# Down-projection scale broadcast moved to a DRAM round trip, activation prefetch and FFN lead-in rescheduled, constant loads moved to the scalar queue

A Trainium2 kernel in raw Bass for eight cores, reviewed for correctness before it was run.

## The reference

~~~python
import numpy as np
import jax
import jax.numpy as jnp
def _softmax(x, axis=-1):
    return jax.nn.softmax(x, axis=axis)
def _gelu(x):
    return jax.nn.gelu(x, approximate=True)
def _silu(x):
    return jax.nn.silu(x)
def _sigmoid(x):
    return jax.nn.sigmoid(x)
def _layernorm(x, axis=-1, eps=1e-5):
    m = jnp.mean(x, axis=axis, keepdims=True)
    v = jnp.var(x, axis=axis, keepdims=True)
    return (x - m) / jnp.sqrt(v + eps)
def _scatter_add(tgt, idx, src, axis=0):
    return tgt.at[idx].add(src)
def _segment_sum(src, seg, n):
    return jax.ops.segment_sum(src, seg, n)
kernel_name = 'mk_prb_d1_jaxref_1024_896dfb'
def setup_inputs(seed: int = 0):
    np.random.seed(seed)
    _w = jnp.asarray
    def _L0_attn_setup():
        import jax, jax.numpy as jnp
        import numpy as np
        D_MODEL = 1024
        B, S = (4, 4096)
        def _linear_scan(x_scan, a):
            def combine(l, r):
                al, xl = l
                ar, xr = r
                return (al * ar, ar * xl + xr)
            _, h = jax.lax.associative_scan(combine, (a, x_scan), axis=1)
            return h
        key = jax.random.key(seed)
        ks = jax.random.split(key, 4)
        scale = 1.0 / np.sqrt(D_MODEL)
        return {'x': jax.random.normal(ks[0], (B, S, D_MODEL), dtype=jnp.float32), 'Wg': jax.random.normal(ks[1], (D_MODEL, D_MODEL), dtype=jnp.float32) * scale, 'bg': jnp.zeros((D_MODEL,), dtype=jnp.float32), 'Wv': jax.random.normal(ks[2], (D_MODEL, D_MODEL), dtype=jnp.float32) * scale, 'bv': jnp.zeros((D_MODEL,), dtype=jnp.float32), 'Wd': jax.random.normal(ks[3], (D_MODEL, D_MODEL), dtype=jnp.float32) * scale, 'bd': jnp.ones((D_MODEL,), dtype=jnp.float32)}
    _L0_attn_in = _L0_attn_setup()
    def _L0_ffn_setup():
        import jax, jax.numpy as jnp
        import numpy as np
        HIDDEN = 1024
        INNER = 4096
        def _weight_quant(w):
            scale = 1.0 / jnp.clip(jnp.mean(jnp.abs(w)), 1e-05)
            wq = jnp.clip(jnp.round(w * scale), -1.0, 1.0) / scale
            return w + jax.lax.stop_gradient(wq - w)
        def _act_quant(x):
            scale = 127.0 / jnp.clip(jnp.max(jnp.abs(x), axis=-1, keepdims=True), 1e-05)
            xq = jnp.clip(jnp.round(x * scale), -128.0, 127.0) / scale
            return x + jax.lax.stop_gradient(xq - x)
        def _bitlinear(x, w):
            return jnp.einsum('bsi,oi->bso', _act_quant(x), _weight_quant(w))
        key = jax.random.key(seed)
        k0, k1, k2, k3 = jax.random.split(key, 4)
        x = jax.random.normal(k0, (4, 2048, HIDDEN), dtype=jnp.float32)
        w_gate = jax.random.normal(k1, (INNER, HIDDEN), dtype=jnp.float32) / np.sqrt(HIDDEN)
        w_up = jax.random.normal(k2, (INNER, HIDDEN), dtype=jnp.float32) / np.sqrt(HIDDEN)
        w_down = jax.random.normal(k3, (HIDDEN, INNER), dtype=jnp.float32) / np.sqrt(INNER)
        return {'x': x, 'w_gate': w_gate, 'w_up': w_up, 'w_down': w_down}
    _L0_ffn_in = _L0_ffn_setup()
    _d = {
        "L0_attn_x": _L0_attn_in["x"],
        "L0_attn_Wg": _L0_attn_in["Wg"],
        "L0_attn_bg": _L0_attn_in["bg"],
        "L0_attn_Wv": _L0_attn_in["Wv"],
        "L0_attn_bv": _L0_attn_in["bv"],
        "L0_attn_Wd": _L0_attn_in["Wd"],
        "L0_attn_bd": _L0_attn_in["bd"],
        "L0_ffn_w_gate": _L0_ffn_in["w_gate"],
        "L0_ffn_w_up": _L0_ffn_in["w_up"],
        "L0_ffn_w_down": _L0_ffn_in["w_down"],
    }
    _x0 = _d["L0_attn_x"]
    _d["L0_attn_x"] = jax.random.normal(jax.random.fold_in(jax.random.key(seed), 1), (8, 4096, 1024), dtype=_x0.dtype)
    del _x0
    return _d
def reference(L0_attn_x, L0_attn_Wg, L0_attn_bg, L0_attn_Wv, L0_attn_bv, L0_attn_Wd, L0_attn_bd, L0_ffn_w_gate, L0_ffn_w_up, L0_ffn_w_down):
    def _L0_attn_ref(x, Wg, bg, Wv, bv, Wd, bd):
        import jax, jax.numpy as jnp
        import numpy as np
        D_MODEL = 1024
        B, S = (4, 4096)
        def _linear_scan(x_scan, a):
            def combine(l, r):
                al, xl = l
                ar, xr = r
                return (al * ar, ar * xl + xr)
            _, h = jax.lax.associative_scan(combine, (a, x_scan), axis=1)
            return h
        g = jnp.einsum('bsd,de->bse', x, Wg) + bg
        v = jnp.einsum('bsd,de->bse', x, Wv) + bv
        d = jnp.einsum('bsd,de->bse', x, Wd) + bd
        x_scan = jax.nn.sigmoid(g) * jnp.tanh(v)
        a = 0.001 + 0.998 * jax.nn.sigmoid(d)
        return _linear_scan(x_scan, a)
    def _L0_ffn_ref(x, w_gate, w_up, w_down):
        import jax, jax.numpy as jnp
        import numpy as np
        HIDDEN = 1024
        INNER = 4096
        def _weight_quant(w):
            scale = 1.0 / jnp.clip(jnp.mean(jnp.abs(w)), 1e-05)
            wq = jnp.clip(jnp.round(w * scale), -1.0, 1.0) / scale
            return w + jax.lax.stop_gradient(wq - w)
        def _act_quant(x):
            scale = 127.0 / jnp.clip(jnp.max(jnp.abs(x), axis=-1, keepdims=True), 1e-05)
            xq = jnp.clip(jnp.round(x * scale), -128.0, 127.0) / scale
            return x + jax.lax.stop_gradient(xq - x)
        def _bitlinear(x, w):
            return jnp.einsum('bsi,oi->bso', _act_quant(x), _weight_quant(w))
        gate = jax.nn.silu(_bitlinear(x, w_gate))
        up = _bitlinear(x, w_up)
        return _bitlinear(gate * up, w_down)
    x = L0_attn_x
    xn = _layernorm(x, axis=-1)
    x = x + _L0_attn_ref(xn, L0_attn_Wg, L0_attn_bg, L0_attn_Wv, L0_attn_bv, L0_attn_Wd, L0_attn_bd) + _L0_ffn_ref(xn, L0_ffn_w_gate, L0_ffn_w_up, L0_ffn_w_down)
    return x
~~~

## The kernel before

This version passed the check below.

~~~python
import numpy as np
import concourse.bass as bass
import concourse.mybir as mybir
from concourse.bass_utils import run_bass_kernel_spmd
from contextlib import ExitStack
F32 = mybir.dt.float32
BF16 = mybir.dt.bfloat16
FP8 = mybir.dt.float8e4
I32 = mybir.dt.int32
AF = mybir.ActivationFunctionType
OP = mybir.AluOpType
AX = mybir.AxisListType
MAGIC = 12582912.0
RSQRT_SEED = 1597463007.0
T_TOK = 4096
D = 1024
INNER = 4096
TB = 512
NB = T_TOK // TB
NT = T_TOK // 128
EPS = 1e-5
SB0 = 16512
A0 = SB0
B0 = A0 + 32768
C0 = B0 + 32768
D0 = C0 + 32768
E0 = D0 + 65536
class Sem:
    def __init__(self, name):
        self.name = name
        self.h = None
        self.n = 0
class Line:
    def __init__(self, sem):
        self.sem = sem
        self.code = []
        self.passed = {}
    def need(self, toks):
        for tok in toks:
            if tok is None:
                continue
            sem, val = tok
            if self.passed.get(sem.name, 0) < val:
                self.passed[sem.name] = val
                self.code.append(lambda e, _s=sem, _v=val: e.wait_ge(_s.h, _v))
    def do(self, build, *toks):
        self.need(toks)
        sem = self.sem
        sem.n += 1
        self.code.append(lambda e, _b=build, _s=sem: _b(e).then_inc(_s.h, 1))
        return (sem, sem.n)
    def plain(self, build, *toks):
        self.need(toks)
        self.code.append(lambda e, _b=build: _b(e))
    def dma(self, sem, build, *toks):
        self.need(toks)
        sem.n += 16
        self.code.append(lambda e, _b=build, _s=sem: _b(e).then_inc(_s.h, 16))
        return (sem, sem.n)
    def run(self, e):
        for f in self.code:
            f(e)
def build_program():
    nc = bass.Bass("TRN2", target_bir_lowering=False)
    d_x = nc.dram_tensor("x", [T_TOK, D], F32, kind="ExternalInput").ap()
    d_xT = nc.dram_tensor("xT", [NB, 8, 128, TB], F32, kind="ExternalInput").ap()
    d_wa = nc.dram_tensor("wattn", [24, 128, 1024], F32, kind="ExternalInput").ap()
    d_w = [nc.dram_tensor(n, [16, 128, 2048], F32, kind="ExternalInput").ap()
           for n in ("wgate", "wup", "wdown")]
    d_bias = nc.dram_tensor("biasT", [128, 24], F32, kind="ExternalInput").ap()
    d_cst = nc.dram_tensor("consts", [128, 4], F32, kind="ExternalInput").ap()
    d_idf = nc.dram_tensor("identf", [128, 128], F32, kind="ExternalInput").ap()
    d_ones = nc.dram_tensor("ones", [128, 128], F32, kind="ExternalInput").ap()
    d_out = nc.dram_tensor("out", [NB, 8, 128, TB], F32, kind="ExternalOutput").ap()
    d_hT = nc.dram_tensor("scr_hT", [NB, 8, 128, TB], F32, kind="Internal").ap()
    es = ExitStack()
    def at(name, shape, dt, off):
        return nc.alloc_sbuf_tensor_at(name, shape, dt, offset=off)
    with es:
        Wq = [at("Wgq", [128, 16384 * 2], FP8, A0), at("Wuq", [128, 16384 * 2], FP8, B0),
              at("Wdq", [128, 16384 * 2], FP8, C0)]
        wa_stage = [at(f"wast{j}", [128, 1024], F32, C0 + j * 4096) for j in range(8)]
        wq_stage = [at(f"wqst{j}", [128, 2048], F32, C0 + j * 8192) for j in range(4)]
        wq_stage16 = [at(f"wqsh{j}", [128, 2048], BF16, C0 + j * 8192) for j in range(4)]
        wd_stage = [at(f"wdst{j}", [128, 2048], F32, D0 + 32768 + j * 8192) for j in range(4)]
        wd_stage16 = [at(f"wdsh{j}", [128, 2048], BF16, D0 + 32768 + j * 8192) for j in range(4)]
        Wa = at("Wa", [128, 24 * 1024], BF16, D0)
        xnT = [at(f"xnT{j}", [128, 8, TB], BF16, D0 + 49152 + j * 8192) for j in range(2)]
        qT = [at(f"qT{j}", [128, 32, TB], BF16, D0 + j * 32768) for j in range(2)]
        o = E0
        xs_off = [o, o + 4096]
        o += 8192
        tr = [at(f"tr{j}", [128, 1024], BF16, o + j * 2048) for j in range(3)]
        o += 6144
        xqT_off = o
        xqT = [at(f"xqT{j}", [128, 8, 128], BF16, o + j * 2048) for j in range(2)]
        o += 4096
        hx = [at(f"hx{j}", [128, TB], F32, o + j * 2048) for j in range(4)]
        xt = hx[2:4]
        o += 8192
        bc_off = o
        bc = at("bc", [128, TB], F32, o)
        o += 2048
        H_off = o
        H = at("H", [128, INNER], F32, o)
        o += 16384
        xin = [at("xin0", [128, D], F32, xs_off[0]), at("xin1", [128, D], F32, xs_off[1]),
               at("xin2", [128, D], F32, H_off + 8192), at("xin3", [128, D], F32, H_off + 12288)]
        sg = [at("sg0", [128, TB], F32, H_off), at("sg1", [128, TB], F32, H_off + 2048)]
        th = [at("th0", [128, TB], F32, H_off + 4096), at("th1", [128, TB], F32, xqT_off + 2048)]
        sd = [at("sd0", [128, TB], F32, H_off + 6144), at("sd1", [128, TB], F32, bc_off)]
        sm = {"o": o}
        def small(name, cols, dt=F32):
            t = at(name, [128, cols], dt, sm["o"])
            sm["o"] += -(-cols * 4 // 32) * 32
            return t
        idf = small("idf", 128)
        ones = small("ones_sb", 128)
        diag = small("diag", 128)
        bias = small("bias", 24)
        cst = small("cst", 4)
        carry = small("carry", 8)
        mv = at("mv", [128, NT, 2], F32, sm["o"])
        sm["o"] += NT * 8
        rstd = small("rstd", NT)
        bn = at("bn", [128, 4, 12], F32, sm["o"])
        sm["o"] += 192
        ve = small("ve", 4)
        n1 = small("n1", 4)
        n2 = small("n2", 4)
        acc = small("acc", 48)
        wsc = small("wsc", 24)
        dx = small("dx", 4)
        q_s = small("q_s", 16)
        dpall = small("dpall", NT)
        assert sm["o"] <= 229344, sm["o"]
        pb = [nc.alloc_psum_tensor(f"pb{j}", [128, 512], F32) for j in range(8)]
        sems = {}
        def sem(name):
            s = Sem(name)
            s.h = es.enter_context(nc.semaphore(name))
            sems[name] = s
            return s
        G = sem("G")
        pe, dve, act = Line(sem("PE_s")), Line(sem("DVE_s")), Line(sem("ACT_s"))
        sp, pool = Line(None), Line(None)
        XL = [sem(f"XL{j}") for j in range(4)]
        WL = [sem(f"WL{j}") for j in range(8)]
        UL = [sem(f"UL{j}") for j in range(4)]
        DL = [sem(f"DL{j}") for j in range(4)]
        TR = [sem(f"TR{j}") for j in range(3)]
        HS = [sem(f"HS{j}") for j in range(4)]
        HL = [sem(f"HL{j}") for j in range(2)]
        XT = [sem(f"XT{j}") for j in range(2)]
        OS = [sem(f"OS{j}") for j in range(2)]
        C_MAGIC = cst[:, 0:1]
        C_NMAGIC1 = cst[:, 1:2]
        for dst, src in ((cst, d_cst), (bias, d_bias), (idf, d_idf), (ones, d_ones)):
            pool.dma(G, lambda e, o=dst, i=src: e.dma_start(out=o[:], in_=i))
        consts_in = (G, G.n)
        ring = {"n": 0, "free": [None, None, None]}
        def turn(fill, out_ap, *out_free):
            j = ring["n"] % 3
            ring["n"] += 1
            full = fill(tr[j], ring["free"][j])
            tok = sp.dma(TR[j], lambda e, o=out_ap, i=tr[j]: e.dma_start_transpose(o, i[:]),
                         full, *out_free)
            ring["free"][j] = tok
            return tok
        x_free = [None] * 4
        x_full = {}
        xnT_full = {}
        xnT_free = {}
        def load_x(i, j):
            x_full[i] = sp.dma(XL[j], lambda e, o=xin[j], i_=d_x[i * 128:(i + 1) * 128, :]:
                               e.dma_start(out=o[:], in_=i_), x_free[j])
        bn_done = {}
        def stats(i, j):
            t = i % 4
            a = dve.do(lambda e, o=bn[:, t, 0:6], i_=xin[j][:, 0:512]: e.bn_stats(o, i_), x_full[i])
            b = dve.do(lambda e, o=bn[:, t, 6:12], i_=xin[j][:, 512:1024]: e.bn_stats(o, i_))
            bn_done[i] = dve.do(lambda e, o=mv[:, i, :], i_=bn[:, t, :]: e.bn_aggr(o, i_), a, b)
        rstd_done = {}
        def newton(b):
            var4 = mv[:, 4 * b:4 * b + 4, 1]
            y = rstd[:, 4 * b:4 * b + 4]
            yi = y.bitcast(I32)
            t = dve.do(lambda e: e.tensor_scalar(ve[:], var4, EPS, None, OP.add), bn_done[4 * b + 3])
            t = dve.do(lambda e: e.tensor_scalar(n1[:].bitcast(I32), ve[:].bitcast(I32), 1, None, OP.logical_shift_right), t)
            t = dve.do(lambda e: e.tensor_scalar(yi, n1[:].bitcast(I32), -1.0, RSQRT_SEED, OP.mult, OP.add), t)
            for _ in range(3):
                t = dve.do(lambda e: e.tensor_tensor(n1[:], y, y, OP.mult), t)
                t = dve.do(lambda e: e.scalar_tensor_tensor(n2[:], n1[:], -0.5, ve[:], OP.mult, OP.mult), t)
                t = dve.do(lambda e: e.scalar_tensor_tensor(y, n2[:], 1.5, y, OP.add, OP.mult), t)
            rstd_done[b] = t
        def norm(i, j):
            b, t = divmod(i, 4)
            def fill(tile, free):
                tok = dve.do(lambda e, o=tile, i_=xin[j], m=mv[:, i, 0:1], r=rstd[:, i:i + 1]:
                             e.tensor_scalar(o[:], i_[:], m, r, OP.subtract, OP.mult),
                             rstd_done[b], free)
                x_free[j] = tok
                return tok
            tok = turn(fill, xnT[b % 2][:, :, t * 128:(t + 1) * 128], xnT_free.get(b - 2))
            xnT_full.setdefault(b, []).append(tok)
        wa_full = {}
        wa_free = {}
        wa_cast = {}
        def load_wa(t):
            wa_full[t] = sp.dma(WL[t % 8], lambda e, o=wa_stage[t % 8], i_=d_wa[t]:
                                e.dma_start(out=o[:], in_=i_), wa_free.get(t - 8))
        def cast_wa(t):
            m, mat = divmod(t, 3)
            dst, src = Wa[:, t * 1024:(t + 1) * 1024], wa_stage[t % 8]
            if mat == 0 or (mat == 2 and m % 2):
                tok = act.do(lambda e: e.activation(dst, src[:], AF.Copy, bias=0.0, scale=1.0), wa_full[t])
            else:
                tok = dve.do(lambda e: e.tensor_copy(dst, src[:]), wa_full[t])
            wa_free[t] = tok
            wa_cast[t] = tok
        visits = [(0, 0, u) for u in range(16)] + [(1, 0, u) for u in range(16)]
        visits += [(0, 1, u) for u in range(16)] + [(1, 1, u) for u in range(16)]
        visits += [(2, 0, u) for u in range(16)]
        n_c = len(visits)
        visits += [(2, 1, u) for u in range(16)]
        v_full = {}
        v_done = {}
        sc_done = {}
        wq_done = {0: {}, 1: {}, 2: {}}
        abs_done = {}
        def stage_of(v):
            return (wq_stage[v % 4], wq_stage16[v % 4], UL[v % 4]) if v < n_c else \
                (wd_stage[v % 4], wd_stage16[v % 4], DL[v % 4])
        def load_visit(v, *toks):
            mat, _, u = visits[v]
            buf, _, s = stage_of(v)
            free = v_done.get(v - 4) if v != n_c and (v < n_c or v >= n_c + 4) else None
            v_full[v] = sp.dma(s, lambda e: e.dma_start(out=buf[:], in_=d_w[mat][u]), free, *toks)
        def visit(v):
            mat, second, u = visits[v]
            buf, half, _ = stage_of(v)
            c = 8 * mat
            if not second:
                tok = act.do(lambda e, a=acc[:, mat * 16 + u:mat * 16 + u + 1]:
                             e.activation(buf[:], buf[:], AF.Abs, bias=0.0, scale=1.0, accum_out=a), v_full[v])
                v_done[v] = tok
                abs_done[mat] = tok
                return
            dst = Wq[mat][:, u * 2048:(u + 1) * 2048]
            if u % 2 == 0:
                tok = dve.do(lambda e, s=wsc[:, c + 3:c + 4]:
                             e.tensor_scalar(dst, buf[:], s, None, OP.is_lt, saturate=False),
                             v_full[v], sc_done[mat])
                tok = dve.do(lambda e, s=wsc[:, c + 2:c + 3]:
                             e.scalar_tensor_tensor(dst, buf[:], s, dst, OP.is_gt, OP.subtract, saturate=False), tok)
            else:
                tok = act.do(lambda e, s=wsc[:, c:c + 1]:
                             e.activation(buf[:], buf[:], AF.Identity, bias=C_MAGIC, scale=s),
                             v_full[v], sc_done[mat])
                tok = act.do(lambda e: e.activation(half[:], buf[:], AF.Relu, bias=C_NMAGIC1, scale=1.0), tok)
                tok = dve.do(lambda e: e.tensor_scalar(dst, half[:], 2.0, -1.0, OP.min, OP.add, saturate=False), tok)
            v_done[v] = tok
            wq_done[mat][u] = tok
        misc_free = {"t": None}
        def mean_sum(mat):
            return dve.do(lambda e, o=wsc[:, 8 * mat + 5:8 * mat + 6], i=acc[:, mat * 16:mat * 16 + 16]:
                          e.tensor_reduce(o, i, AX.X, OP.add), abs_done[mat])
        def mean_bcast(mat, tok):
            return pe.do(lambda e, r=wsc[:, 8 * mat + 5:8 * mat + 6]:
                         e.matmul(pb[7][:, 0:1], ones[:], r, start=True, stop=True), tok, misc_free["t"])
        def mean_scales(mat, tok):
            c = 8 * mat
            col = [wsc[:, c + k:c + k + 1] for k in range(6)]
            t = dve.do(lambda e: e.tensor_scalar(col[4], pb[7][:, 0:1], 1.0 / (D * INNER), EPS, OP.mult, OP.max), tok)
            misc_free["t"] = t
            t = dve.do(lambda e: e.reciprocal(col[0], col[4]), t)
            t = dve.do(lambda e: e.reciprocal(col[1], col[0]), t)
            t = dve.do(lambda e: e.tensor_scalar(col[2], col[1], 0.5, None, OP.mult), t)
            sc_done[mat] = dve.do(lambda e: e.tensor_scalar(col[3], col[1], -0.5, None, OP.mult), t)
        xq_full = {}
        xq_scale = {}
        xqT_free = {}
        def ffn_x1(i):
            j = i % 2
            x = xin[j]
            s = [q_s[:, k:k + 1] for k in range(4)]
            t = dve.do(lambda e, m=mv[:, i, 0:1], r=rstd[:, i:i + 1]:
                       e.tensor_scalar(x[:], x[:], m, r, OP.subtract, OP.mult), x_full[i])
            t = dve.do(lambda e: e.tensor_reduce(s[0], x[:], AX.X, OP.max, apply_absolute_value=True), t)
            t = dve.do(lambda e: e.tensor_scalar(s[1], s[0], EPS, None, OP.max), t)
            t2 = dve.do(lambda e: e.reciprocal(s[2], s[1]), t)
            ts = dve.do(lambda e: e.tensor_scalar(s[3], s[2], 127.0, None, OP.mult), t2)
            xq_scale[i] = dve.do(lambda e, o=dx[:, 2 * j:2 * j + 1], w=wsc[:, 1:2]:
                                 e.tensor_scalar(o, s[1], 1.0 / 127.0, w, OP.mult, OP.mult),
                                 sc_done[0], silu_done.get(i - 2))
            xq_scale[i] = dve.do(lambda e, o=dx[:, 2 * j + 1:2 * j + 2], w=wsc[:, 9:10]:
                                 e.tensor_scalar(o, s[1], 1.0 / 127.0, w, OP.mult, OP.mult), sc_done[1])
            xq_round[i] = act.do(lambda e: e.activation(x[:], x[:], AF.Identity, bias=C_MAGIC, scale=s[3]), ts)
        xq_round = {}
        silu_done = {}
        def ffn_x2(i):
            j = i % 2
            def fill(tile, free):
                tok = dve.do(lambda e, o=tile: e.tensor_scalar(o[:], xin[j][:], -MAGIC, None, OP.add),
                             xq_round[i], free)
                x_free[j] = tok
                return tok
            xq_full[i] = turn(fill, xqT[j][:], xqT_free.get(i - 2) if i > 1 else scan_done.get(63))
        load_x_order = [(0, j) for j in range(4)]
        for i, j in load_x_order:
            load_x(j, j)
        n_wa = {"n": 0}
        def load_wa_to(n):
            while n_wa["n"] < min(n, 24):
                load_wa(n_wa["n"])
                n_wa["n"] += 1
        load_wa_to(8)
        dve.need([consts_in])
        act.need([consts_in])
        pe.need([consts_in])
        t0 = dve.do(lambda e: e.memset(carry[:], 0.0))
        carry_tok = [t0] * 8
        for j in range(4):
            stats(j, j)
        newton(0)
        for j in range(4):
            norm(j, j)
        for t in range(6):
            cast_wa(t)
        bank_free = [None] * 8
        h_free = [None] * 4
        h_stored = {}
        scan_done = {}
        step_rel = {}
        nv = {"load": 0, "done": 0}
        def loads_to(n):
            while nv["load"] < min(n, n_c):
                v = nv["load"]
                load_visit(v, *([wa_free[16 + 2 * v], wa_free[17 + 2 * v]] if v < 4 else []))
                nv["load"] += 1
        def visits_to(n):
            while nv["done"] < min(n, n_c):
                loads_to(nv["done"] + 1)
                visit(nv["done"])
                nv["done"] += 1
                loads_to(nv["done"] + 4)
        mean_tok = {}
        for b in range(NB):
            for m in range(8):
                s = 8 * b + m
                base = 3 * (s % 2)
                if b == 0:
                    load_wa_to(8 + 3 * (m + 1))
                if m == 0 and b + 1 < NB:
                    for j in range(4):
                        load_x(4 * (b + 1) + j, j)
                if b == NB - 1 and m == 0:
                    load_x(0, 0)
                    load_x(1, 1)
                toks = []
                for mat in range(3):
                    t = 3 * m + mat
                    bank = pb[base + mat]
                    pe.need([bank_free[base + mat]])
                    if m == 0 and mat == 0:
                        pe.need(xnT_full[b])
                    if b == 0:
                        pe.need([wa_cast[t]])
                    for k in range(8):
                        def mm(e, l=Wa[:, t * 1024 + k * 128:t * 1024 + (k + 1) * 128],
                               r=xnT[b % 2][:, k, :], o=bank[:], k=k):
                            return e.matmul(o, l, r, start=(k == 0), stop=(k == 7))
                        if k < 7:
                            pe.plain(mm)
                        else:
                            toks.append(pe.do(mm))
                if m == 7:
                    xnT_free[b] = toks[2]
                p = s % 2
                fr = scan_done.get(s - 2)
                a1 = act.do(lambda e, o=sg[p], i=pb[base], c=bias[:, m:m + 1]:
                            e.activation(o[:], i[:], AF.Sigmoid, bias=c, scale=1.0), toks[0], fr)
                a2 = act.do(lambda e, o=th[p], i=pb[base + 1], c=bias[:, 8 + m:9 + m]:
                            e.activation(o[:], i[:], AF.Tanh, bias=c, scale=1.0), toks[1])
                a3 = act.do(lambda e, o=sd[p], i=pb[base + 2], c=bias[:, 16 + m:17 + m]:
                            e.activation(o[:], i[:], AF.Sigmoid, bias=c, scale=1.0), toks[2])
                bank_free[base], bank_free[base + 1], bank_free[base + 2] = a1, a2, a3
                a4 = act.do(lambda e, o=sd[p]: e.activation(o[:], o[:], AF.Copy, bias=0.001, scale=0.998), a3)
                hj = s % 4
                d1 = dve.do(lambda e, o=sg[p], i=th[p]: e.tensor_tensor(o[:], o[:], i[:], OP.mult), a2)
                d2 = dve.do(lambda e, o=hx[hj], a=sd[p], i=sg[p], c=carry[:, m:m + 1]:
                            e.tensor_tensor_scan(o[:], a[:], i[:], c, OP.mult, OP.add),
                            a4, d1, h_free[hj], carry_tok[m])
                scan_done[s] = d2
                carry_tok[m] = dve.do(lambda e, o=carry[:, m:m + 1], i=hx[hj][:, TB - 1:TB]:
                                      e.tensor_copy(o, i), d2)
                h_free[hj] = h_stored[(b, m)] = sp.dma(
                    HS[hj], lambda e, o=d_hT[b, m], i=hx[hj]: e.dma_start(out=o, in_=i[:]), d2)
                h_free[hj] = h_stored[(b, m)]
                if b == 0 and m < 6:
                    for t in range(3 * (m + 2), 3 * (m + 3)):
                        cast_wa(t)
                if b + 1 < NB:
                    if 1 <= m <= 4:
                        stats(4 * (b + 1) + m - 1, m - 1)
                    if m == 5:
                        newton(b + 1)
                        norm(4 * (b + 1), 0)
                        norm(4 * (b + 1) + 1, 1)
                    if m == 6:
                        norm(4 * (b + 1) + 2, 2)
                        norm(4 * (b + 1) + 3, 3)
                if s == 7:
                    loads_to(4)
                if s >= 8:
                    visits_to((s - 7) * 64 // 54)
                for mat in (0, 1):
                    if mat in abs_done and mat not in mean_tok and nv["done"] >= 16 * (mat + 1):
                        mean_tok[mat] = [s, mean_sum(mat), None]
                    if mat in mean_tok and mat not in sc_done and s == mean_tok[mat][0] + 1:
                        mean_scales(mat, mean_bcast(mat, mean_tok[mat][1]))
                if s == 62:
                    ffn_x1(0)
                if s == 63:
                    ffn_x2(0)
        visits_to(64)
        attn_done = (pe.sem, pe.sem.n)
        h_w = {}
        q_done = {}
        stt_done = {}
        qT_full = {}
        down_done = {}
        ev_done = {}
        bc_tok = {"full": None, "free": None}
        dp_done = {}
        last_scan = scan_done[63]
        def quant_scales(i):
            s = [q_s[:, 4 + k:5 + k] for k in range(8)]
            t = dve.do(lambda e: e.tensor_reduce(s[2], H[:, 3072:4096], AX.X, OP.max, apply_absolute_value=True),
                       stt_done[(i, 7)])
            t = dve.do(lambda e: e.tensor_reduce(s[3], q_s[:, 4:7], AX.X, OP.max), t)
            t = dve.do(lambda e: e.tensor_scalar(s[4], s[3], EPS, None, OP.max), t)
            t2 = dve.do(lambda e: e.reciprocal(s[5], s[4]), t)
            t2 = dve.do(lambda e: e.tensor_scalar(s[6], s[5], 127.0, None, OP.mult), t2)
            dp_done[i] = dve.do(lambda e, o=dpall[:, i:i + 1], w=wsc[:, 17:18]:
                                e.tensor_scalar(o, s[4], 1.0 / 127.0, None, OP.mult), t)
            return t2
        def quant_round(i, pc, tok):
            hp = H[:, pc * 1024:(pc + 1) * 1024]
            q_done[(i, pc, 0)] = act.do(lambda e: e.activation(hp, hp, AF.Identity, bias=C_MAGIC, scale=q_s[:, 10:11]),
                                        tok)
        def quant_turn(i, pc):
            b, t = divmod(i, 4)
            hp = H[:, pc * 1024:(pc + 1) * 1024]
            def fill(tile, free):
                tok = dve.do(lambda e, o=tile: e.tensor_scalar(o[:], hp, -MAGIC, None, OP.add),
                             q_done[(i, pc, 0)], free)
                q_done[(i, pc, 1)] = tok
                return tok
            free = down_done.get((b - 2, 7)) if b >= 2 else (attn_done if b == 0 else v_done[n_c + 15])
            more = [v_done[n_c + k] for k in range(12, 16)] if b == 1 else []
            tok = turn(fill, qT[b % 2][:, pc * 8:(pc + 1) * 8, t * 128:(t + 1) * 128], free, *more)
            qT_full.setdefault(b, []).append(tok)
        def down_scale(i):
            t = dve.do(lambda e, c=dpall[:, i:i + 1], w=wsc[:, 17:18]:
                       e.tensor_scalar(diag[:], idf[:], c, w, OP.mult, OP.mult), dp_done[i], sc_done[2], misc_mm["t"])
            k = i % 4
            misc_mm["t"] = pe.do(lambda e, o=pb[7][:, k * 128:(k + 1) * 128]:
                                 e.matmul(o, ones[:], diag[:], start=True, stop=True), t, misc_free["t"])
            if k == 3:
                bc_tok["full"] = act.do(lambda e: e.activation(bc[:], pb[7][:], AF.Copy, bias=0.0, scale=1.0),
                                        misc_mm["t"], bc_tok["free"])
                misc_free["t"] = bc_tok["full"]
        misc_mm = {"t": None}
        gcount = {"load": 0, "done": 0}
        hx_full = {}
        hx_free = [h_stored[(7, 4)], h_stored[(7, 5)]]
        xt_free = [h_stored[(7, 6)], h_stored[(7, 7)]]
        def load_hx(g):
            b, m = divmod(g, 8)
            j = g % 2
            t1 = sp.dma(HL[j], lambda e: e.dma_start(out=hx[j][:], in_=d_hT[b, m]), hx_free[j], h_stored[(b, m)])
            t2 = sp.dma(XT[j], lambda e: e.dma_start(out=xt[j][:], in_=d_xT[b, m]), xt_free[j])
            hx_full[g] = (t1, t2)
        def down(g, bank):
            b, m = divmod(g, 8)
            j = g % 2
            pe.need([bank_free[bank]])
            if m == 0:
                pe.need(qT_full[b])
            if g < 8:
                pe.need([wq_done[2][2 * m], wq_done[2][2 * m + 1]])
            for c in range(32):
                def mm(e, l=Wq[2][:, (m * 32 + c) * 128:(m * 32 + c + 1) * 128], r=qT[b % 2][:, c, :],
                       o=pb[bank][:], c=c):
                    return e.matmul(o, l, r, start=(c == 0), stop=(c == 31))
                if c < 31:
                    pe.plain(mm)
                else:
                    down_done[(b, m)] = pe.do(mm)
            a = dve.do(lambda e: e.tensor_tensor(hx[j][:], hx[j][:], xt[j][:], OP.add), *hx_full[g])
            t = dve.do(lambda e: e.tensor_tensor(xt[j][:], pb[bank][:], bc[:], OP.mult),
                       down_done[(b, m)], bc_tok["full"], a)
            bank_free[bank] = t
            bc_tok["free"] = t
            t = dve.do(lambda e: e.tensor_tensor(hx[j][:], hx[j][:], xt[j][:], OP.add), t)
            xt_free[j] = t
            hx_free[j] = sp.dma(OS[j], lambda e: e.dma_start(out=d_out[b, m], in_=hx[j][:]), t)
            if g + 2 < 64:
                load_hx(g + 2)
        load_hx(0)
        load_hx(1)
        place = {}
        for g in range(64):
            b, m = divmod(g, 8)
            if b == 0:
                place[(5 * 8 + 1 + 3 * m)] = g
            elif b < 6:
                place[(4 * (b + 1) + m // 2) * 8 + 3 + 4 * (m % 2)] = g
            elif b == 6 and m < 6:
                place[(28 + m // 2) * 8 + 3 + 4 * (m % 2)] = g
        wv = {"load": n_c, "done": n_c}
        pair = 0
        qtok = None
        for i in range(NT):
            if i + 2 < NT:
                load_x(i + 2, i % 2)
            for s in range(8):
                sl = 8 * i + s
                pg, pu = 2 * (sl % 3), 2 * (sl % 3) + 1
                for mat, bank in ((0, pg), (1, pu)):
                    pe.need([bank_free[bank]])
                    if s == 0 and mat == 0:
                        pe.need([xq_full[i]])
                    if i == 0:
                        pe.need([wq_done[mat][2 * s], wq_done[mat][2 * s + 1]])
                    for k in range(8):
                        def mm(e, l=xqT[i % 2][:, k, :], r=Wq[mat][:, (s * 8 + k) * 512:(s * 8 + k + 1) * 512],
                               o=pb[bank][:], k=k):
                            return e.matmul(o, l, r, start=(k == 0), stop=(k == 7))
                        if k < 7:
                            pe.plain(mm)
                        else:
                            tok = pe.do(mm)
                    if mat == 0:
                        g_tok = tok
                    else:
                        u_tok = tok
                if s == 7:
                    xqT_free[i] = u_tok
                if i > 0 and s == 0:
                    quant_round(i - 1, 0, qtok)
                    quant_round(i - 1, 1, None)
                    quant_turn(i - 1, 0)
                    quant_turn(i - 1, 1)
                if i > 0 and s == 1:
                    quant_round(i - 1, 2, None)
                    quant_turn(i - 1, 2)
                if i > 0 and s == 2:
                    quant_round(i - 1, 3, None)
                    quant_turn(i - 1, 3)
                hs = H[:, s * 512:(s + 1) * 512]
                free = q_done[(i - 1, s // 2, 1)] if i > 0 else last_scan
                a = act.do(lambda e, o=hs, p=pb[pg], c=dx[:, 2 * (i % 2):2 * (i % 2) + 1]:
                           e.activation(o, p[:], AF.Silu, bias=0.0, scale=c), g_tok, free, xq_scale[i])
                bank_free[pg] = a
                if s == 7:
                    silu_done[i] = a
                t = dve.do(lambda e, o=hs, p=pb[pu], c=dx[:, 2 * (i % 2) + 1:2 * (i % 2) + 2]:
                           e.scalar_tensor_tensor(o, p[:], c, o, OP.mult, OP.mult), a, u_tok)
                bank_free[pu] = t
                stt_done[(i, s)] = t
                if s == 4:
                    dve.do(lambda e: e.tensor_reduce(q_s[:, 4:5], H[:, 0:2048], AX.X, OP.max,
                                                     apply_absolute_value=True), stt_done[(i, 3)])
                if s == 6:
                    dve.do(lambda e: e.tensor_reduce(q_s[:, 5:6], H[:, 2048:3072], AX.X, OP.max,
                                                     apply_absolute_value=True), stt_done[(i, 5)])
                if s == 7:
                    qtok = quant_scales(i)
                if i + 1 < NT and s == 2:
                    ffn_x1(i + 1)
                if i + 1 < NT and s == 3:
                    ffn_x2(i + 1)
                if i < 2:
                    visits_to(64 + sl + 1)
                if sl == 17:
                    mw = mean_sum(2)
                if sl == 18:
                    mean_scales(2, mean_bcast(2, mw))
                    for v in range(n_c, n_c + 4):
                        load_visit(v, attn_done)
                if 20 <= sl < 36:
                    v = n_c + sl - 20
                    visit(v)
                    if v + 4 < n_c + 16:
                        load_visit(v + 4)
                if i > 0 and i < 5 and s == 7 and i >= 4:
                    for k in range(4):
                        down_scale(k)
                if i >= 5 and s == 0:
                    pass
                if i >= 5 and s == 3:
                    down_scale(i - 1)
                if sl in place:
                    down(place[sl], 6)
        i = NT - 1
        quant_round(i, 0, qtok)
        for pc in range(1, 4):
            quant_round(i, pc, None)
        for pc in range(4):
            quant_turn(i, pc)
        down(54, 6)
        down(55, 0)
        down_scale(i)
        for m in range(8):
            down(56 + m, (1, 2, 3, 4, 5, 6, 0, 1)[m])
        for j in range(2):
            sp.need([(OS[j], OS[j].n)])
        block = es.enter_context(nc.Block())
        @block.sync
        def _(e):
            sp.run(e)
        @block.gpsimd
        def _(e):
            pool.run(e)
        @block.vector
        def _(e):
            dve.run(e)
        @block.scalar
        def _(e):
            act.run(e)
        @block.tensor
        def _(e):
            pe.run(e)
    return nc
_NC_CACHE = {}
def kernel(L0_attn_x, L0_attn_Wg, L0_attn_bg, L0_attn_Wv, L0_attn_bv,
           L0_attn_Wd, L0_attn_bd, L0_ffn_w_gate, L0_ffn_w_up, L0_ffn_w_down):
    f = np.float32
    x = np.ascontiguousarray(np.asarray(L0_attn_x, dtype=f))
    B = x.shape[0]
    wa = np.stack([np.asarray(w, f).reshape(8, 128, 8, 128) for w in (L0_attn_Wg, L0_attn_Wv, L0_attn_Wd)])
    wa = np.ascontiguousarray(wa.transpose(3, 0, 2, 1, 4)).reshape(24, 128, 1024)
    bias = np.concatenate([np.asarray(v, f).reshape(8, 128).T for v in (L0_attn_bg, L0_attn_bv, L0_attn_bd)], axis=1)
    def gate_up(w):
        w = np.asarray(w, f).reshape(8, 512, 2, 4, 128)
        return np.ascontiguousarray(w.transpose(0, 2, 4, 3, 1)).reshape(16, 128, 2048)
    wd = np.asarray(L0_ffn_w_down, f).reshape(8, 128, 2, 16, 128)
    wd = np.ascontiguousarray(wd.transpose(0, 2, 4, 3, 1)).reshape(16, 128, 2048)
    cst = np.zeros((128, 4), f)
    cst[:, 0] = MAGIC
    cst[:, 1] = -(MAGIC - 1.0)
    common = dict(wattn=wa, wgate=gate_up(L0_ffn_w_gate), wup=gate_up(L0_ffn_w_up), wdown=wd,
                  biasT=np.ascontiguousarray(bias), consts=cst, identf=np.eye(128, dtype=f),
                  ones=np.ones((128, 128), f))
    if "nc" not in _NC_CACHE:
        _NC_CACHE["nc"] = build_program()
    nc = _NC_CACHE["nc"]
    in_maps = []
    for b in range(B):
        xT = np.ascontiguousarray(x[b].reshape(NB, TB, 8, 128).transpose(0, 2, 3, 1))
        in_maps.append(dict(x=np.ascontiguousarray(x[b]), xT=xT, **common))
    res = run_bass_kernel_spmd(nc, in_maps, core_ids=list(range(B)))
    outs = [np.asarray(r["out"], f).transpose(0, 3, 1, 2).reshape(T_TOK, D) for r in res.results]
    return np.stack(outs, axis=0)
~~~

## The change

The per-token scale of the down projection was spread over partitions with a diagonal build and a ones matmul for each 128-token tile, and a PSUM copy for every four tiles. The new code multiplies four columns at once, stores them to a small DRAM scratch and reads them back as one broadcast row into `bc`, which takes that work off TensorE and ScalarE and drops `identf`. The loads of `x` are issued as soon as their buffers are free, so statistics and normalisation of the next block run earlier. The first FFN tile is prepared at steps 58 and 59, before attention ends, and the constants load from the scalar queue.

~~~diff
--- before.py
+++ after.py
@@ -68,11 +68,11 @@
     d_w = [nc.dram_tensor(n, [16, 128, 2048], F32, kind="ExternalInput").ap()
            for n in ("wgate", "wup", "wdown")]
     d_bias = nc.dram_tensor("biasT", [128, 24], F32, kind="ExternalInput").ap()
     d_cst = nc.dram_tensor("consts", [128, 4], F32, kind="ExternalInput").ap()
-    d_idf = nc.dram_tensor("identf", [128, 128], F32, kind="ExternalInput").ap()
     d_ones = nc.dram_tensor("ones", [128, 128], F32, kind="ExternalInput").ap()
     d_out = nc.dram_tensor("out", [NB, 8, 128, TB], F32, kind="ExternalOutput").ap()
+    d_dp = nc.dram_tensor("scr_dp", [NB, 4, 128], F32, kind="Internal").ap()
     d_hT = nc.dram_tensor("scr_hT", [NB, 8, 128, TB], F32, kind="Internal").ap()
     es = ExitStack()
     def at(name, shape, dt, off):
         return nc.alloc_sbuf_tensor_at(name, shape, dt, offset=off)
@@ -113,11 +113,10 @@
         def small(name, cols, dt=F32):
             t = at(name, [128, cols], dt, sm["o"])
             sm["o"] += -(-cols * 4 // 32) * 32
             return t
-        idf = small("idf", 128)
         ones = small("ones_sb", 128)
-        diag = small("diag", 128)
+        dps = small("dps", NT)
         bias = small("bias", 24)
         cst = small("cst", 4)
         carry = small("carry", 8)
         mv = at("mv", [128, NT, 2], F32, sm["o"])
@@ -152,12 +151,13 @@
         HS = [sem(f"HS{j}") for j in range(4)]
         HL = [sem(f"HL{j}") for j in range(2)]
         XT = [sem(f"XT{j}") for j in range(2)]
         OS = [sem(f"OS{j}") for j in range(2)]
+        DP, BC = sem("DP"), sem("BC")
         C_MAGIC = cst[:, 0:1]
         C_NMAGIC1 = cst[:, 1:2]
-        for dst, src in ((cst, d_cst), (bias, d_bias), (idf, d_idf), (ones, d_ones)):
-            pool.dma(G, lambda e, o=dst, i=src: e.dma_start(out=o[:], in_=i))
+        for dst, src in ((cst, d_cst), (bias, d_bias), (ones, d_ones)):
+            act.dma(G, lambda e, o=dst, i=src: e.dma_start(out=o[:], in_=i))
         consts_in = (G, G.n)
         ring = {"n": 0, "free": [None, None, None]}
         def turn(fill, out_ap, *out_free):
             j = ring["n"] % 3
@@ -314,9 +314,8 @@
             while n_wa["n"] < min(n, 24):
                 load_wa(n_wa["n"])
                 n_wa["n"] += 1
         load_wa_to(8)
-        dve.need([consts_in])
         act.need([consts_in])
         pe.need([consts_in])
         t0 = dve.do(lambda e: e.memset(carry[:], 0.0))
         carry_tok = [t0] * 8
@@ -350,14 +349,11 @@
                 s = 8 * b + m
                 base = 3 * (s % 2)
                 if b == 0:
                     load_wa_to(8 + 3 * (m + 1))
-                if m == 0 and b + 1 < NB:
+                if b == 0 and m == 1:
                     for j in range(4):
-                        load_x(4 * (b + 1) + j, j)
-                if b == NB - 1 and m == 0:
-                    load_x(0, 0)
-                    load_x(1, 1)
+                        load_x(4 + j, j)
                 toks = []
                 for mat in range(3):
                     t = 3 * m + mat
                     bank = pb[base + mat]
@@ -399,18 +395,24 @@
                 h_free[hj] = h_stored[(b, m)]
                 if b == 0 and m < 6:
                     for t in range(3 * (m + 2), 3 * (m + 3)):
                         cast_wa(t)
-                if b + 1 < NB:
-                    if 1 <= m <= 4:
-                        stats(4 * (b + 1) + m - 1, m - 1)
-                    if m == 5:
-                        newton(b + 1)
-                        norm(4 * (b + 1), 0)
-                        norm(4 * (b + 1) + 1, 1)
-                    if m == 6:
-                        norm(4 * (b + 1) + 2, 2)
-                        norm(4 * (b + 1) + 3, 3)
+                n, late = b + 1, 3 if b == 0 else 0
+                if n < NB:
+                    if m - late in (0, 1):
+                        for j in (2 * (m - late), 2 * (m - late) + 1):
+                            stats(4 * n + j, j)
+                    if m - late == 2:
+                        newton(n)
+                    if m - late in (2, 3):
+                        for j in (2 * (m - late) - 4, 2 * (m - late) - 3):
+                            norm(4 * n + j, j)
+                if m - late == 4 and b + 2 < NB:
+                    for j in range(4):
+                        load_x(4 * (b + 2) + j, j)
+                if m == 4 and b + 2 == NB:
+                    load_x(0, 0)
+                    load_x(1, 1)
                 if s == 7:
                     loads_to(4)
                 if s >= 8:
                     visits_to((s - 7) * 64 // 54)
@@ -418,11 +420,11 @@
                     if mat in abs_done and mat not in mean_tok and nv["done"] >= 16 * (mat + 1):
                         mean_tok[mat] = [s, mean_sum(mat), None]
                     if mat in mean_tok and mat not in sc_done and s == mean_tok[mat][0] + 1:
                         mean_scales(mat, mean_bcast(mat, mean_tok[mat][1]))
-                if s == 62:
+                if s == 58:
                     ffn_x1(0)
-                if s == 63:
+                if s == 59:
                     ffn_x2(0)
         visits_to(64)
         attn_done = (pe.sem, pe.sem.n)
         h_w = {}
@@ -460,19 +462,15 @@
             free = down_done.get((b - 2, 7)) if b >= 2 else (attn_done if b == 0 else v_done[n_c + 15])
             more = [v_done[n_c + k] for k in range(12, 16)] if b == 1 else []
             tok = turn(fill, qT[b % 2][:, pc * 8:(pc + 1) * 8, t * 128:(t + 1) * 128], free, *more)
             qT_full.setdefault(b, []).append(tok)
-        def down_scale(i):
-            t = dve.do(lambda e, c=dpall[:, i:i + 1], w=wsc[:, 17:18]:
-                       e.tensor_scalar(diag[:], idf[:], c, w, OP.mult, OP.mult), dp_done[i], sc_done[2], misc_mm["t"])
-            k = i % 4
-            misc_mm["t"] = pe.do(lambda e, o=pb[7][:, k * 128:(k + 1) * 128]:
-                                 e.matmul(o, ones[:], diag[:], start=True, stop=True), t, misc_free["t"])
-            if k == 3:
-                bc_tok["full"] = act.do(lambda e: e.activation(bc[:], pb[7][:], AF.Copy, bias=0.0, scale=1.0),
-                                        misc_mm["t"], bc_tok["free"])
-                misc_free["t"] = bc_tok["full"]
-        misc_mm = {"t": None}
+        def down_scale(b):
+            cols = slice(4 * b, 4 * b + 4)
+            t = dve.do(lambda e, w=wsc[:, 17:18]: e.tensor_scalar(dps[:, cols], dpall[:, cols], w, None, OP.mult),
+                       dp_done[4 * b + 3], sc_done[2])
+            t = sp.dma(DP, lambda e: e.dma_start(out=d_dp[b].rearrange("t p -> p t"), in_=dps[:, cols]), t)
+            row = d_dp[b].rearrange("(o t) p -> o (t p)", o=1).to_broadcast([128, TB])
+            bc_tok["full"] = sp.dma(BC, lambda e: e.dma_start(out=bc[:], in_=row), t, bc_tok["free"], last_scan)
         gcount = {"load": 0, "done": 0}
         hx_full = {}
         hx_free = [h_stored[(7, 4)], h_stored[(7, 5)]]
         xt_free = [h_stored[(7, 6)], h_stored[(7, 7)]]
@@ -594,15 +592,12 @@
                     v = n_c + sl - 20
                     visit(v)
                     if v + 4 < n_c + 16:
                         load_visit(v + 4)
-                if i > 0 and i < 5 and s == 7 and i >= 4:
-                    for k in range(4):
-                        down_scale(k)
-                if i >= 5 and s == 0:
-                    pass
-                if i >= 5 and s == 3:
-                    down_scale(i - 1)
+                if i == 4 and s == 7:
+                    down_scale(0)
+                if i >= 8 and i % 4 == 0 and s == 0:
+                    down_scale(i // 4 - 1)
                 if sl in place:
                     down(place[sl], 6)
         i = NT - 1
         quant_round(i, 0, qtok)
@@ -611,9 +606,9 @@
         for pc in range(4):
             quant_turn(i, pc)
         down(54, 6)
         down(55, 0)
-        down_scale(i)
+        down_scale(NB - 1)
         for m in range(8):
             down(56 + m, (1, 2, 3, 4, 5, 6, 0, 1)[m])
         for j in range(2):
             sp.need([(OS[j], OS[j].n)])
@@ -651,10 +646,9 @@
     cst = np.zeros((128, 4), f)
     cst[:, 0] = MAGIC
     cst[:, 1] = -(MAGIC - 1.0)
     common = dict(wattn=wa, wgate=gate_up(L0_ffn_w_gate), wup=gate_up(L0_ffn_w_up), wdown=wd,
-                  biasT=np.ascontiguousarray(bias), consts=cst, identf=np.eye(128, dtype=f),
-                  ones=np.ones((128, 128), f))
+                  biasT=np.ascontiguousarray(bias), consts=cst, ones=np.ones((128, 128), f))
     if "nc" not in _NC_CACHE:
         _NC_CACHE["nc"] = build_program()
     nc = _NC_CACHE["nc"]
     in_maps = []
~~~

## The check

The check is the build for the chip, then a run in the instruction-level simulator with its race detector on. The run must end, and the outputs must be finite and agree with the reference within bounds. The ways it can end:

A. it passes
B. a data race: two accesses to the same memory (SBUF, PSUM or DRAM) that nothing orders, a PSUM bank conflict among them
C. a semaphore race: a wait that different increments can meet, or an increment or clear that is not ordered with a wait and can change what the wait sees
D. deadlock or hang: instructions wait on each other for ever, whether the build finds the cycle, the simulator stops, or the run times out
E. NaN or inf turns up in an output or on the way
F. wrong values: finite, but they differ from the reference by more than the check allows
G. a read of memory that was never written or still holds another tile's data, or an access out of bounds
H. the build refuses the kernel: no space, an operand or instruction that the hardware rules do not allow, or a check of the builder such as low-precision accumulation
I. the chip stops the program with an error

## The review, before the run

**`bc` and the DRAM scratch (most changed).** `dpall` and `dps` are DVE-written. The `dps` write waits on `dp_done[4*b+3]` and `sc_done[2]`, both monotonic DVE counts, so columns 4b..4b+3 are complete. The store waits for that token. The broadcast load waits for the store's full `DP` count of 16(b+1), so the DRAM read follows the write. `dps` columns and `d_dp[b]` are distinct per block, so neither is reused.

`bc` also serves as `sd1`. The load waits on `last_scan`, the last reader of `sd1`, and that scan waited on the ScalarE write. Later loads wait on `bc_tok["free"]`, the last DVE multiply that read `bc`. Each `down` waits on the current `bc_tok["full"]`.

**Trace order of `down_scale`.**
- Block 0: `down_scale(0)` at sl=39; its downs run from sl=41 to 62.
- Block 1: `down_scale(1)` at sl=64, after sl=62 and before its first down at sl=67.
- Blocks 2 to 6: i=12, 16, 20, 24, 28 at s=0. The previous block's last down is at s=7 of i−1, and the first new one at s=3.
- Block 7: after `down(55, 0)` and before `down(56, …)`.

No down takes the wrong block's scale, and `dp_done[4*b+3]` always exists already.

**Layout.** The store puts `dps[p, 4b+t]` at `d_dp[b][t, p]`. The row `(t p)` gives `bc[:, t*128+p]`, the same token order as the old `k*128` slices. The product is the same.

**SP queue and deadlock.** SP blocks on `dps`, then on `DP`, then on the old `bc` readers. All those DVE operations were emitted earlier and depend only on earlier SP entries. No cycle.

**Prefetch.**
- Block 0 loads tiles 4–7 at m=1, takes stats at m=3 and 4, runs newton at m=5, norms at m=5 and 6, and loads tiles 8–11 at m=7.
- Blocks 1 to 6 take stats at m=0 and 1, newton at 2, norms at 2 and 3. Blocks 1 to 5 load the next tiles at m=4 (28–31 in block 5).
- Block 6 reloads tiles 0 and 1 at m=4.

Every `x_full` is set before its stats. Every load waits for the norm that frees `xin[j]`. `xnT_free[b-1]` is set before the norms of block b+1 ask for it. `xin2` and `xin3` lie above the sg/th/sd area of `H`; their last readers precede scan 63, which gates Silu.

**Early FFN tile.** At s=59 `scan_done.get(63)` is None, so the transpose into `xqT[0]` no longer waits for the last scan. `th1` sits at `xqT_off + 2048`, and `xqT[0]` takes exactly 8×128×2 = 2048 bytes below it. Only `xqT[1]` overlaps `th1`. `ffn_x2(1)` is traced in the FFN loop, where `scan_done[63]` exists. `sc_done[1]` is set at s=35, well before `ffn_x1(0)` at 58.

**Constants.** Three ACT DMAs bring `G` to 48, and ACT and PE wait for 48. DVE drops its wait; it only used `idf`, which is gone. `cst` and `bias` are read by ACT, `ones` by PE. The Pool program is now empty.

**PSUM.** `pb[7]` is used only for the mean broadcasts, guarded by `misc_free`. Attention and FFN banks 0–5 and down bank 6 in the loop are unchanged.

**Space and reads.** Small tensors shrink, and offsets stay multiples of 32. Nothing new is read unwritten.

**Least trust.** The store to `d_dp[b].rearrange("t p -> p t")` has a DRAM innermost stride of 128 elements. The Trainium skill, "DMA: Bandwidth & Descriptors", says such a last dimension becomes one descriptor per element. Here that is 512 four-byte pieces, far below the 65,535 per-engine limit: slow, but legal on the chip. A builder check on strided DMA is the remaining doubt. The broadcast repeats only its source, which that page allows.

Chances: A 74%, B 6%, C 1%, D 3%, E 1%, F 2%, G 2%, H 10%, I 1%.

Forecast: A

## The result

The version was refused by the build.

~~~text
ValueError: Your last dimension for scr_dp ap.ap=[[1, 128], [128, 4]] isn't contiguous! This results in O(n) DMAs for 1 element each. Fix or silence with `dma_start(..., allow_slow_non_contiguous=True)` or `with nc.allow_non_contiguous_dma(reason=...)`, which add [1, 1] padding
  line 618, in _: sp.run(e)
  line 62, in run: f(e)
  line 58, in <lambda>: self.code.append(lambda e, _b=build, _s=sem: _b(e).then_inc(_s.h, 16))
  line 470, in <lambda>: t = sp.dma(DP, lambda e: e.dma_start(out=d_dp[b].rearrange("t p -> p t"), in_=dps[:, cols]), t)
~~~

## The repair

A later version passed the same check. Against the failing version:

~~~diff
--- before.py
+++ after.py
@@ -391,8 +391,7 @@
                 carry_tok[m] = dve.do(lambda e, o=carry[:, m:m + 1], i=hx[hj][:, TB - 1:TB]:
                                       e.tensor_copy(o, i), d2)
                 h_free[hj] = h_stored[(b, m)] = sp.dma(
-                    HS[hj], lambda e, o=d_hT[b, m], i=hx[hj]: e.dma_start(out=o, in_=i[:]), d2)
-                h_free[hj] = h_stored[(b, m)]
+                    HS[hj], lambda e, o=d_hT[b, m], i=hx[hj]: e.dma_start(out=o, in_=i[:]), carry_tok[m])
                 if b == 0 and m < 6:
                     for t in range(3 * (m + 2), 3 * (m + 3)):
                         cast_wa(t)
@@ -467,7 +466,7 @@
             cols = slice(4 * b, 4 * b + 4)
             t = dve.do(lambda e, w=wsc[:, 17:18]: e.tensor_scalar(dps[:, cols], dpall[:, cols], w, None, OP.mult),
                        dp_done[4 * b + 3], sc_done[2])
-            t = sp.dma(DP, lambda e: e.dma_start(out=d_dp[b].rearrange("t p -> p t"), in_=dps[:, cols]), t)
+            t = sp.dma(DP, lambda e: e.dma_start(out=d_dp[b].rearrange("t p -> p t"), in_=dps[:, cols], allow_slow_non_contiguous=True), t)
             row = d_dp[b].rearrange("(o t) p -> o (t p)", o=1).to_broadcast([128, TB])
             bc_tok["full"] = sp.dma(BC, lambda e: e.dma_start(out=bc[:], in_=row), t, bc_tok["free"], last_scan)
         gcount = {"load": 0, "done": 0}
~~~

## Which parts matter

Each of these was run through the same check:

- only the part of the repair at lines 394 to 395 (from `HS[hj], lambda e, o=d_hT[b, m], i=hx[hj]: e.dma_start(out=o, in_=i[:])`) of the failing version: was refused by the build, as before
- only the part of the repair at lines 470 to 470 (from `t = sp.dma(DP, lambda e: e.dma_start(out=d_dp[b].rearrange("t p -> p t`) of the failing version: failed with a data race ("RaceCondition: Single-core race (core 0) / WRITE(hx3_83) without proper synchronization with prior op READ(hx3_83) which is DVE instruction #497, but this WRITE is only synchronized with DVE instructions through #496. The current op is SDMA packets on HWDGE queue of SP (qSPDynamicHW) engines 0,1,2,3,4,5,6,7,8,9,10,11,12,13,14,15 (#228 on engine 0). / Prior Instruction I-2427 : DVE TensorCopy out=[dt.float32@carry_100_set+7:[[8, 128], [1, 1]]] in=[dt.float32@hx3_83_set+511:[[512, 128], [1, 1]]]  update:S[DVE_s]++1")

## Why

**The refusal.** The new `down_scale` stores four columns of `dps` through a transposed view of the scratch: `e.dma_start(out=d_dp[b].rearrange("t p -> p t"), in_=dps[:, cols])`. `d_dp[b]` has shape [4, 128] and is contiguous in `p`. The rearranged view has `p` first with step 1 and count 128, then `t` with step 128 and count 4. These are the numbers in the message: `[[1, 128], [128, 4]]`. The last dimension steps by 128 elements, so each contiguous run is one element, 128 × 4 = 512 of them. The builder refuses this DMA unless it is told to allow it.

The error appears late because `Line.dma` only stores a lambda. The DMA is built when `sp.run(e)` walks the list inside the block. SP entries are built in order, so the first one refused is that of `down_scale(0)`.

**The repair line for it.** `allow_slow_non_contiguous=True` on that store removes the refusal. It permits the pattern and does not make it contiguous. By the message it adds `[1, 1]` padding. The one-element pieces remain, and so does their cost. The run with only the other part was refused as before, so this line is necessary.

**A second fault behind the first.** With only the flag, the check stops at a race: a DMA WRITE of `hx3` that is not ordered after DVE #497, a read of `hx3` column 511 into `carry+7`. The code fixes the place:
- The only DMAs that write `hx[3]` are the `xt[1]` loads in `load_hx`, since `xt = hx[2:4]`.
- Loads for g ≥ 3 wait for a later DVE add through `xt_free[j] = t`, so the write is that of `load_hx(1)`.
- Column 7 of `carry` means m = 7. The last such copy is at s = 63, where hj = 63 % 4 = 3.

`load_hx(1)` waits for `h_stored[(7, 7)]`. That store waits only for `d2`, the scan. The carry copy is the next DVE instruction, which matches #496 and #497. Nothing makes SP wait for it.

The earlier version had the same tokens but passed. There `ffn_x2(0)` was traced at s = 63, after the carry copy. Its transpose made SP wait for a later DVE count before SP reached `load_hx`. The change moved `ffn_x2(0)` to s = 59, and that incidental order went with it. The one `visits_to` load that SP still issues at s = 63 waits for a ScalarE token and does not replace it. This account of why the earlier version passed is read from the code; no run isolates the move.

**The repair line for the race.** Making the `hT` store wait for `carry_tok[m]` instead of `d2` cures it. The store now follows the carry copy, and the load follows the store. The copy itself waits for `d2`, so the data are still complete. Deleting the second `h_free[hj] = h_stored[(b, m)]` changes nothing, because the chained assignment above it already sets that value.

**Not settled.** Whether a contiguous form of the scratch store would also have passed was not run. The cost of the slow store was not measured.

## On a chip

The refused store would be legal but inefficient on a chip: the Trainium skill, "DMA: Bandwidth & Descriptors", says a non-contiguous last dimension lowers to one descriptor per element, here 512 per block, far below its limit of 65,535 per engine. The race behind it is a real unordered read and overwrite, but by the code the carry copied at s = 63 is never read again, so it should not change the output; no chip run is shown.

## The review in hindsight

The review picked out the right line as the one of least trust and computed the 128-element stride and the 512 pieces. It then concluded "slow, but legal on the chip" and gave H only 10%, forecasting A. It named a builder check on strided DMA as the remaining doubt but gave it too little weight, although the check begins with the build. The code gave a warning: every other plain `dma_start` in the file has a contiguous last dimension on both sides, so the earlier pass said nothing about this pattern, and the new call carries no permission of any kind.

The review also missed the second fault. On the early FFN tile it noted that "the transpose into `xqT[0]` no longer waits for the last scan" and checked the overlap of `xqT[0]` with `th1`, the token of `ffn_x2(1)` and `sc_done[1]`. It did not ask which later SP entries had relied on the queue standing behind that transpose. Following `xt_free[1] = h_stored[(7, 7)]` back to `d2`, and noticing that the carry copy after `d2` also reads `hx[hj]`, would have shown that the `xt[1]` load had lost its only order after that read. The space and layout findings, including the token order of `bc`, are not contradicted by any run shown.

## What to carry to other kernels

When a change adds a DMA through a rearranged view, write out its step and count pairs; a last dimension with a step other than 1 can be refused by the builder even when the chip could execute it. When work is moved earlier in an in-order queue, list the waits it carried there and find which later entries depended on them. A buffer's free token must cover every reader that nothing else orders before the next write, including a small copy issued after the main producer, not just the store that hands the buffer on.
